# A change to a kernel

A Trainium2 kernel in Tile for eight cores. Each change is traced through the code before it is run; then its result is given, and at the end why.

## The inputs

From the reference program:

~~~python
kernel_name = 'mk_seq_postln_d1_jaxref_r4_aea2b0'
~~~

The reference program's inputs, by name, type and shape, before any split over the cores:

~~~text
L0_attn_x: bfloat16 [8, 512, 256]
L0_attn_w_down_q: bfloat16 [128, 256]
L0_attn_w_down_kv: bfloat16 [128, 256]
L0_attn_w_up_q: bfloat16 [1024, 128]
L0_attn_w_up_k: bfloat16 [1024, 128]
L0_attn_w_up_v: bfloat16 [1024, 128]
L0_attn_w_out: bfloat16 [256, 1024]
L0_attn_ln_scale: bfloat16 [256]
L0_attn_ln_bias: bfloat16 [256]
L0_ffn_w1_w: bfloat16 [1024, 256]
L0_ffn_w1_s: bfloat16 [1024]
L0_ffn_w2_w: bfloat16 [1024, 256]
L0_ffn_w2_s: bfloat16 [1024]
L0_ffn_h1_w: bfloat16 [1024, 1024]
L0_ffn_h1_s: bfloat16 [1024]
L0_ffn_h2_w: bfloat16 [1024, 1024]
L0_ffn_h2_s: bfloat16 [1024]
L0_ffn_w3_w: bfloat16 [256, 1024]
L0_ffn_w3_s: bfloat16 [256]
~~~

## The kernel

This version passes the check below.

~~~python
import numpy as np
import ml_dtypes
from contextlib import ExitStack
from concourse import mybir
BF = mybir.dt.bfloat16
FP16 = mybir.dt.float16
F32 = mybir.dt.float32
AF = mybir.ActivationFunctionType
OP = mybir.AluOpType
AX = mybir.AxisListType
CORES = ("core_a", "core_b", "hbm")
def input_shard_spec():
    return {
        "L0_attn_x": (CORES, None, None),
    }
def _tables():
    bf = ml_dtypes.bfloat16
    ident = np.eye(128, dtype=np.float32)
    sel = np.zeros((128, 128), np.float32)
    sel[0, :] = 1.0
    sel[64, :] = 1.0
    inv = 1.0 / 10000.0 ** (np.arange(0, 64, 2, dtype=np.float32) / 64)
    ang = np.outer(np.arange(512, dtype=np.float32), inv)
    full_c = np.concatenate([np.cos(ang), np.cos(ang)], -1)[:, ::2]
    full_s = np.concatenate([np.sin(ang), np.sin(ang)], -1)[:, ::2]
    freq = (np.arange(128) % 64) // 2
    cos = full_c.T[freq]
    sin = full_s.T[freq] * np.where(np.arange(128) % 2 == 0, -1.0, 1.0)[:, None]
    a = np.concatenate([ident, 2.0 * ident, sel], 1).astype(bf)
    b = np.concatenate([cos, sin, ident], 1).astype(np.float16)
    return a, b
def kernel(tc, ins, outs):
    nc = tc.nc
    out = outs[0]
    x = ins["L0_attn_x"]
    EPS = 1e-5
    tabA, tabB = _tables()
    tA = nc.inline_tensor(tabA, name="tabA")
    tB = nc.inline_tensor(tabB, name="tabB")
    ET = mybir.EngineType
    with ExitStack() as es:
        cst = es.enter_context(tc.sbuf_pool(name="cst", bufs=1))
        wk = es.enter_context(tc.sbuf_pool(name="wk", bufs=2))
        psx = es.enter_context(tc.psum_pool(name="psx", bufs=1))
        psum_stack = ExitStack()
        pse = psum_stack.enter_context(tc.psum_pool(name="pse", bufs=3))
        psv = psum_stack.enter_context(tc.psum_pool(name="psv", bufs=1))
        def etile(dt=F32):
            return pse.tile([128, 2, 512 if dt == F32 else 1024], dt, tag="e", name="e")
        def vtile(n=512, dt=F32):
            return psv.tile([128, n], dt, tag="v", name="v")
        def xtile(n=512, dt=F32):
            return psx.tile([128, n], dt, tag="x", name="x")
        consts = cst.tile([128, 384], BF, name="consts")
        ident, ident2, sel = [consts[:, i * 128:(i + 1) * 128] for i in range(3)]
        x_sb = cst.tile([128, 4, 256], BF, name="x_sb")
        tab = cst.tile([128, 1152], FP16, name="tab")
        cosT, sinT, ident16 = tab[:, 0:512], tab[:, 512:1024], tab[:, 1024:1152]
        wd = cst.tile([128, 2, 256], BF, name="wd")
        rowsL = cst.tile([4, 128], BF, name="rowsL")
        rows = cst.tile([32, 128], BF, name="rows")
        wT = {nm: cst.tile([128, 1024], BF, name="wT_" + nm) for nm in "qkv"}
        wTs = cst.tile([128, 2, 256], BF, name="wTs")
        wgO = cst.tile([128, 8, 256], BF, name="wgO")
        wgA = cst.tile([128, 2, 2, 1024], BF, name="wgA")
        wgB = cst.tile([128, 8, 8, 128], BF, name="wgB")
        wgC = cst.tile([128, 8, 8, 128], BF, name="wgC")
        wg3 = cst.tile([128, 8, 256], BF, name="wg3")
        s3 = cst.tile([128, 256], BF, name="s3")
        def row(ap):
            return ap.rearrange("(a b) -> a b", b=128)
        es.enter_context(tc.manual_schedule())
        x_r = x[0].rearrange("(c p) f -> p c f", p=128)
        nc.sync.dma_start(out=x_sb[:, 0:2], in_=x_r[:, 0:2])
        nc.sync.dma_start(out=x_sb[:, 2:4], in_=x_r[:, 2:4])
        nc.scalar.dma_start(out=wd[:, 0, :], in_=ins["L0_attn_w_down_q"][:, :])
        nc.sync.dma_start(out=consts[:], in_=tA[:, :])
        nc.scalar.dma_start(out=wd[:, 1, :], in_=ins["L0_attn_w_down_kv"][:, :])
        nc.sync.dma_start(out=rowsL[0:2, :], in_=row(ins["L0_attn_ln_scale"][:]))
        nc.scalar.dma_start(out=tab[:, 1024:1152], in_=tB[:, 1024:1152])
        nc.sync.dma_start(out=rowsL[2:4, :], in_=row(ins["L0_attn_ln_bias"][:]))
        for nm in "qkv":
            nc.sync.dma_start_transpose(out=wT[nm][:], in_=ins["L0_attn_w_up_" + nm][:, :])
        for i, nm in enumerate(["w1_s", "w2_s", "h1_s", "h2_s"]):
            nc.sync.dma_start(out=rows[8 * i:8 * i + 8, :], in_=row(ins["L0_ffn_" + nm][:]))
        nc.sync.dma_start(out=s3[:], in_=ins["L0_ffn_w3_s"][:].rearrange("(o f) -> o f", o=1).broadcast_to([128, 256]))
        def load_wide(dst, nm):
            for i in range(2):
                yield lambda i=i: nc.sync.dma_start_transpose(
                    out=dst[:, 4 * i:4 * i + 4, :], in_=ins[nm][:, i * 512:(i + 1) * 512])
        def load_rows(dst, nm):
            for i in range(2):
                yield lambda i=i: nc.sync.dma_start_transpose(
                    out=dst[:, :, i * 512:(i + 1) * 512], in_=ins[nm][i * 512:(i + 1) * 512, :])
        def load_blocks(dst, nm):
            for o in range(8):
                yield lambda o=o: nc.sync.dma_start_transpose(
                    out=dst[:, o], in_=ins[nm][o * 128:(o + 1) * 128, :])
        loads = [*load_wide(wgO, "L0_attn_w_out"), *load_rows(wgA[:, 0], "L0_ffn_w1_w"),
                 *load_rows(wgA[:, 1], "L0_ffn_w2_w"), *load_wide(wg3, "L0_ffn_w3_w"),
                 *load_blocks(wgB, "L0_ffn_h1_w"), *load_blocks(wgC, "L0_ffn_h2_w")]
        def load(n):
            for f in loads[:n]:
                f()
            del loads[:n]
        every = [cst.tile([128, 8, n * 256], BF, name=f"every{i}") for i, n in enumerate((2, 1, 1))]
        def gather(dst, src, sem):
            inc = cc.remote_dma_broadcast_einops(dst, src, remote_sem=sem, repeat="R p f -> S p R f")
            cc.wait_inc(sem, inc, acquire=[dst])
        warm = cst.tile([128, 512], BF, name="warm")
        nc.vector.memset(warm[:], 0.0)
        mhalf = cst.tile([128, 4], F32, name="mhalf")
        nc.gpsimd.memset(mhalf[:], -0.5)
        one4 = cst.tile([128, 4], F32, name="one4")
        nc.gpsimd.memset(one4[:], 1.0)
        nc.gpsimd.tensor_tensor(one4[:], one4[:], mhalf[:], op=OP.pow)
        mts = [cst.tile([128, 512], BF, name=f"mt{i}") for i in range(2)]
        for m in mts:
            nc.gpsimd.memset(m[:], 0.0)
        v_sb = cst.tile([128, 4, 16, 65], BF, name="v_sb")
        nc.gpsimd.memset(v_sb[:, :, :, 64:65], 1.0)
        def rstd_of(mv, n, tag):
            t = wk.tile([128, n], F32, tag="ve" + tag, name="ve")
            nc.gpsimd.tensor_scalar(t[:], mv, EPS, None, op0=OP.add)
            r = wk.tile([128, n], F32, tag="rs" + tag, name="rs")
            nc.gpsimd.tensor_tensor(r[:], t[:], mhalf[:, 0:n], op=OP.pow)
            return r
        st = cst.tile([128, 4, 6], F32, name="st")
        mv = cst.tile([128, 4, 2], F32, name="mv")
        rs = []
        for hf in range(2):
            for c in (2 * hf, 2 * hf + 1):
                nc.vector.bn_stats(st[:, c, :], x_sb[:, c, :])
            for c in (2 * hf, 2 * hf + 1):
                nc.vector.bn_aggr(mv[:, c, :], st[:, c, :])
            rs.append(rstd_of(mv[:, 2 * hf:2 * hf + 2, 1], 2, f"a{hf}"))
        wps = etile()
        def warm_pe(n):
            for _ in range(n):
                nc.tensor.matmul(wps[:, 0, :], warm[:, 0:128], warm[:], start=True, stop=True)
        warm_pe(8)
        wdT = cst.tile([128, 2, 2, 128], BF, name="wdT")
        scl = cst.tile([128, 4], F32, name="scl")
        pt = vtile(1024, BF)
        for a in range(2):
            for b in range(2):
                o = (a * 2 + b) * 128
                nc.tensor.transpose(pt[:, o:o + 128], wd[:, a, b * 128:(b + 1) * 128], ident)
        nc.tensor.transpose(pt[:, 512:516], rowsL[:], ident[0:4, 0:4])
        nc.scalar.copy(wdT[:].rearrange("p a b f -> p (a b f)"), pt[:, 0:512])
        nc.scalar.copy(scl[:], pt[:, 512:516])
        nc.scalar.dma_start(out=tab[:, 0:1024], in_=tB[:, 0:1024])
        warm_pe(3)
        xh = cst.tile([128, 4, 256], FP16, name="xh")
        for c in range(4):
            nc.vector.tensor_scalar(xh[:, c, :], x_sb[:, c, :], mv[:, c, 0:1], rs[c // 2][:, c % 2:c % 2 + 1],
                                    op0=OP.subtract, op1=OP.mult)
        def up_swap(i):
            src = wT["qk"[i]][:, 0:256].rearrange("p (j e) -> p j e", e=2)
            dst = wTs[:, i, :].rearrange("p (j e) -> p j e", e=2)
            for e in range(2):
                nc.gpsimd.tensor_copy(dst[:, :, 1 - e], src[:, :, e])
        ph = [xtile(512, FP16), etile(FP16)[:, 0, 0:512]]
        for c in range(4):
            for d in range(2):
                nc.tensor.transpose(ph[d][:, c * 128:(c + 1) * 128], xh[:, c, d * 128:(d + 1) * 128], ident16)
        up_swap(0)
        up_swap(1)
        hT = cst.tile([128, 2, 512], FP16, name="hT")
        nc.scalar.activation(hT[:, 0, :], ph[0], AF.Identity, scale=scl[:, 0:1], bias=scl[:, 2:3])
        nc.vector.tensor_scalar(hT[:, 1, :], ph[1], scl[:, 1:2], scl[:, 3:4], op0=OP.mult, op1=OP.add)
        cT = [cst.tile([128, 512], FP16, name=f"cT{a}") for a in range(2)]
        pc = [xtile(), vtile()]
        for a in range(2):
            for d in range(2):
                nc.tensor.matmul(pc[a][:], wdT[:, a, d, :], hT[:, d, :], start=d == 0, stop=d == 1)
        nc.vector.tensor_scalar(cT[0][:], pc[0][:], 0.125, None, op0=OP.mult)
        nc.scalar.copy(cT[1][:], pc[1][:])
        qkr = [cst.tile([128, 2, 512], FP16, name=f"r{p}") for p in range(8)]
        cb = cosT.unsqueeze(1).broadcast_to([128, 2, 512])
        sb = sinT.unsqueeze(1).broadcast_to([128, 2, 512])
        AB = {}
        def proj(p, i, ps, swapped=False):
            nm = ("q", "k")[i]
            w = wTs[:, i, p * 128:(p + 1) * 128] if swapped else wT[nm][:, p * 128:(p + 1) * 128]
            nc.tensor.matmul(ps, w, cT[i][:], start=True, stop=True)
        def ab_tiles(p):
            AB[p] = [wk.tile([128, 2, 512], FP16, tag=t, name=t) for t in ("A", "B", "t1", "t2")]
        def stage_P(p, i, ps):
            if i == 0:
                ab_tiles(p)
            A, B = AB[p][0:2]
            proj(p, i, ps)
            nc.scalar.copy(A[:, i, :], ps)
            if i == 1:
                for e in range(2):
                    nc.sync.dma_start(out=B[e:128:2], in_=A[1 - e:128:2])
        def rope_t1(p):
            (nc.vector if p in (1, 2, 3, 5) else nc.gpsimd).tensor_tensor(AB[p][2][:], AB[p][0][:], cb, op=OP.mult)
        def rope_r(p):
            A, B, t1, t2 = AB[p]
            nc.gpsimd.tensor_tensor(t2[:], B[:], sb, op=OP.mult)
            nc.gpsimd.tensor_tensor(qkr[p][:], t1[:], t2[:], op=OP.add)
        load(3)
        ab_tiles(0)
        A, B, t1, t2 = AB[0]
        pAq, pBq, pAk, pBk = etile(), etile(), etile(), vtile()
        proj(0, 0, pAq[:, 0, :])
        proj(0, 0, pBq[:, 0, :], True)
        proj(0, 1, pAk[:, 0, :])
        proj(0, 1, pBk[:], True)
        nc.scalar.copy(A[:, 1, :], pAk[:, 0, :])
        nc.scalar.copy(B[:, 1, :], pBk[:])
        nc.vector.tensor_tensor(t1[:, 0, :], pAq[:, 0, :], cosT, op=OP.mult)
        nc.vector.tensor_tensor(t2[:, 0, :], pBq[:, 0, :], sinT, op=OP.mult)
        nc.vector.tensor_tensor(qkr[0][:, 0, :], t1[:, 0, :], t2[:, 0, :], op=OP.add)
        nc.vector.tensor_tensor(t1[:, 1, :], A[:, 1, :], cosT, op=OP.mult)
        nc.vector.tensor_tensor(t2[:, 1, :], B[:, 1, :], sinT, op=OP.mult)
        nc.vector.tensor_tensor(qkr[0][:, 1, :], t1[:, 1, :], t2[:, 1, :], op=OP.add)
        ab_tiles(1)
        pA, pB = etile(), etile()
        for i in range(2):
            proj(1, i, pA[:, i, :])
        for i in range(2):
            proj(1, i, pB[:, i, :], True)
        nc.scalar.copy(AB[1][0][:].rearrange("p a b -> p (a b)"), pA[:].rearrange("p a b -> p (a b)"))
        nc.scalar.copy(AB[1][1][:].rearrange("p a b -> p (a b)"), pB[:].rearrange("p a b -> p (a b)"))
        DIRECT = (0,)
        mxs = {}
        def stage_M(p, c):
            r = qkr[p]
            s = etile()
            for h in range(2):
                nc.tensor.matmul(s[:, h, :], r[h * 64:(h + 1) * 64, 0, c:512:4],
                                 r[h * 64:(h + 1) * 64, 1, :], start=True, stop=True)
            if c == 0:
                mxs[p] = wk.tile([128, 2, 4], BF, tag="mx", name="mx")
            nc.vector.tensor_reduce(mxs[p][:, :, c], s[:], axis=AX.X, op=OP.max, negate=True)
        def stage_MT(p):
            if p in DIRECT:
                return
            for h in range(2):
                nc.sync.dma_start(out=mts[p % 2][64 * h:64 * h + 1, :].rearrange("o (p c) -> o p c", c=4),
                                  in_=mxs[p][:, h, :])
        pTs = {}
        def stage_X(p, c):
            r = qkr[p]
            s = etile()
            for h in range(2):
                nc.tensor.matmul(s[:, h, :], r[h * 64:(h + 1) * 64, 0, c * 128:(c + 1) * 128],
                                 r[h * 64:(h + 1) * 64, 1, :], start=True, stop=True)
            mx = wk.tile([128, 2], F32, tag="mxd", bufs=3, name="mxd")
            nc.vector.tensor_reduce(mx[:], s[:], axis=AX.X, op=OP.max, negate=True)
            if c == 0:
                pTs[p] = wk.tile([128, 2, 4, 512], BF, tag="pT", bufs=3, name="pT")[:]
            def ex():
                pr = wk.tile([128, 2, 512], BF, tag="pr", bufs=4, name="pr")
                for h in range(2):
                    nc.scalar.activation(pr[:, h, :], s[:, h, :], AF.Exp, bias=mx[:, h:h + 1])
                nc.sync.dma_start_transpose(
                    out=pTs[p].rearrange("p h k q -> p (h k) q")[:, :, c * 128:(c + 1) * 128],
                    in_=pr[:].rearrange("p h k -> p (h k)"))
                if c == 3:
                    pTs[p] = pTs[p].rearrange("p h k q -> p k h q")
            return ex
        def stage_E(p, c, defer=False):
            r = qkr[p]
            if c == 0:
                pTs[p] = wk.tile([128, 4, 2, 512], BF, tag="pT", bufs=3, name="pT")[:]
            pT = pTs[p]
            ss = etile()
            for h in range(2):
                nc.tensor.matmul(ss[:, h, :], r[h * 64:(h + 1) * 64, 1, c * 128:(c + 1) * 128],
                                 r[h * 64:(h + 1) * 64, 0, :], start=True, stop=False)
            for h in range(2):
                nc.tensor.matmul(ss[:, h, :], sel[h * 64:(h + 1) * 64, :],
                                 mts[p % 2][h * 64:(h + 1) * 64, :], start=False, stop=True)
            def ex():
                nc.scalar.activation(pT[:, c], ss[:], AF.Exp)
            if defer:
                return ex
            ex()
        at = cst.tile([128, 4, 1024], BF, name="at")
        atT = cst.tile([128, 8, 512], BF, name="atT")
        avs = {}
        def stage_V(p, i):
            h, half = i // 2, i % 2
            hh = 2 * p + h
            if half == 0:
                avs[hh] = vtile()
            av = avs[hh][:, 0:260].rearrange("p (c f) -> p c f", c=4)
            for c in (2 * half, 2 * half + 1):
                for k in range(4):
                    nc.tensor.matmul(av[:, c, :], pTs[p][:, k, h, c * 128:(c + 1) * 128],
                                     v_sb[:, k, hh, :], start=k == 0, stop=k == 3)
        def stage_N(p, h):
            hh = 2 * p + h
            av = avs[hh][:, 0:260].rearrange("p (c f) -> p c f", c=4)
            rc = wk.tile([128, 4, 1], F32, tag="rc", name="rc")
            nc.vector.reciprocal(rc[:], av[:, :, 64:65])
            nc.vector.tensor_tensor(at[:, :, hh * 64:(hh + 1) * 64], av[:, :, 0:64],
                                    rc[:].broadcast_to([128, 4, 64]), op=OP.mult)
        def stage_AT(p):
            pa = xtile(512, BF)
            for c in range(4):
                nc.tensor.transpose(pa[:, c * 128:(c + 1) * 128], at[:, c, p * 128:(p + 1) * 128], ident)
            nc.scalar.copy(atT[:, p, :], pa[:])
        sclF = cst.tile([128, 32], F32, name="sclF")
        def share_rows():
            p = xtile(64, BF)
            nc.tensor.transpose(p[:, 0:32], rows[:], ident[0:32, 0:32])
            nc.scalar.copy(sclF[:], p[:, 0:32])
        def v_proj(c):
            for hf in range(2):
                p = (xtile if hf else vtile)()
                nc.tensor.matmul(p[:], cT[1][:, c * 128:(c + 1) * 128], wT["v"][:, hf * 512:(hf + 1) * 512],
                                 start=True, stop=True)
                nc.scalar.copy(v_sb[:, c, hf * 8:(hf + 1) * 8, 0:64], p[:].rearrange("p (h f) -> p h f", h=8))
        stage_P(2, 0, xtile()[:])
        stage_P(2, 1, vtile()[:])
        rope_t1(1)
        rope_r(1)
        x0 = [stage_X(0, c) for c in range(3)]
        stage_P(3, 0, xtile()[:])
        stage_P(3, 1, vtile()[:])
        x0[0]()
        x0.append(stage_X(0, 3))
        for f in x0[1:]:
            f()
        rope_t1(2)
        rope_r(2)
        v_proj(0)
        stage_M(1, 0)
        stage_M(1, 1)
        stage_M(1, 2)
        v_proj(1)
        stage_M(1, 3)
        stage_MT(1)
        rope_t1(3)
        rope_r(3)
        v_proj(2)
        v_proj(3)
        stage_M(2, 0)
        stage_P(4, 0, vtile()[:])
        stage_P(4, 1, xtile()[:])
        rope_t1(4)
        rope_r(4)
        stage_M(2, 1)
        share_rows()
        def P(p, i):
            return lambda: stage_P(p, i, xtile()[:])
        def rope(p):
            rope_t1(p)
            rope_r(p)
        def AT(p):
            return lambda: stage_AT(p)
        misc = {
            (1, 0): P(5, 0), (1, 1): P(5, 1), (1, 2): P(6, 0), (1, 3): P(6, 1),
            (2, 0): P(7, 0), (2, 1): AT(0), (2, 3): P(7, 1),
            (3, 1): AT(1), (4, 1): AT(2), (5, 1): AT(3), (6, 1): AT(4), (7, 1): AT(5),
        }
        t1s = {(1, 2): 5, (2, 2): 6, (3, 2): 7}
        yo, rs2 = {}, {}
        def out_proj(c, js):
            if 0 in js:
                yo[c] = xtile(256)[:] if c == 0 else ftile(tag="f")[:]
                nc.tensor.matmul(yo[c], ident2, x_sb[:, c, :], start=True, stop=False)
            for j in js:
                nc.tensor.matmul(yo[c], atT[:, j, c * 128:(c + 1) * 128], wgO[:, j, :],
                                 start=False, stop=j == 7)
        seq = [(p, c) for p in range(8) for c in range(4)]
        for p in range(1, 8):
            for i in range(4):
                s = 4 * p + i
                ex = None
                if s + 6 < len(seq):
                    ex = (stage_X if seq[s + 6][0] in DIRECT else stage_M)(*seq[s + 6])
                if p not in DIRECT:
                    stage_E(p, i)
                if ex:
                    ex()
                if i == 1 and p < 7:
                    stage_MT(p + 1)
                if i != 1:
                    load(1)
                if (p, i) in t1s:
                    rope(t1s[(p, i)])
                stage_V(p - 1, i)
                if i % 2 == 1:
                    stage_N(p - 1, i // 2)
                f = misc.get((p, i))
                if f:
                    f()
        nc.gpsimd.tensor_tensor(wg3[:], wg3[:], s3[:].unsqueeze(1).broadcast_to([128, 8, 256]), op=OP.mult)
        out_proj(0, range(6))
        psum_stack.close()
        psf = es.enter_context(tc.psum_pool(name="psf", bufs=4))
        pss = es.enter_context(tc.psum_pool(name="pss", bufs=3))
        turn = [0]
        def ftile(n=256, dt=F32, tag=None):
            if tag is None:
                tag = "fsfsfsf"[turn[0] % 7]
                turn[0] += 1
            return (psf if tag == "f" else pss).tile([128, n], dt, tag=tag, name=tag)
        cc = es.enter_context(tc.collective(
            replica_groups=[list(range(8))],
            shared_outs=[e[:] for e in every], sems=3))
        epst = cst.tile([128, 1], F32, name="epst")
        nc.gpsimd.memset(epst[:], EPS)
        scr = cst.tile([128, 1], F32, name="scr")
        nc.scalar.activation(scr[:], epst[:], AF.Sqrt)
        def rstd_act(mv, n, tag):
            sd = cst.tile([128, n], F32, name="sd" + tag)
            nc.scalar.activation(sd[:], mv, AF.Sqrt, bias=epst[:], scale=1.0)
            return sd
        def rstd_inv(sd, n, tag):
            r = cst.tile([128, n], F32, name="ri" + tag)
            nc.vector.reciprocal(r[:], sd[:])
            return r
        x1 = cst.tile([128, 4, 256], BF, name="x1")
        x1T = cst.tile([128, 2, 512], BF, name="x1T")
        mv2 = cst.tile([128, 4, 2], F32, name="mv2")
        rc7 = cst.tile([128, 4, 2, 1], F32, name="rc7")
        def tail_V(c):
            pV = ftile(130, tag="s")
            for h in range(2):
                for k in range(4):
                    nc.tensor.matmul(pV[:, h * 65:(h + 1) * 65], pTs[7][:, k, h, c * 128:(c + 1) * 128],
                                     v_sb[:, k, 14 + h, :], start=k == 0, stop=k == 3)
            pVh = pV[:].rearrange("p (h f) -> p h f", h=2)
            nc.vector.reciprocal(rc7[:, c], pVh[:, :, 64:65])
            nc.vector.tensor_tensor(at[:, c, 896:1024].rearrange("p (h f) -> p h f", h=2),
                                    pVh[:, :, 0:64], rc7[:, c].broadcast_to([128, 2, 64]), op=OP.mult)
        def tail_T(c, eng):
            pa = ftile(128, BF, tag="s")
            nc.tensor.transpose(pa[:], at[:, c, 896:1024], ident)
            eng(atT[:, 7, c * 128:(c + 1) * 128], pa[:])
        def ln_stats(c):
            s = wk.tile([128, 6], F32, tag="st2", name="st2")
            nc.vector.bn_stats(s[:], yo[c])
            nc.vector.bn_aggr(mv2[:, c, :], s[:])
        def ln_apply(c):
            nc.vector.tensor_scalar(x1[:, c, :], yo[c], mv2[:, c, 0:1], rs2[c // 2][:, c % 2:c % 2 + 1],
                                    op0=OP.subtract, op1=OP.mult)
        def x1_T(c, eng):
            px = ftile(256, BF, tag="s")
            for d in range(2):
                nc.tensor.transpose(px[:, d * 128:(d + 1) * 128], x1[:, c, d * 128:(d + 1) * 128], ident)
            eng(x1T[:, :, c * 128:(c + 1) * 128], px[:].rearrange("p (d f) -> p d f", d=2))
        tail_V(0)
        tail_V(1)
        pa = ftile(512, BF, tag="s")
        for c in range(4):
            nc.tensor.transpose(pa[:, c * 128:(c + 1) * 128], at[:, c, 768:896], ident)
        nc.vector.tensor_copy(atT[:, 6, :], pa[:])
        out_proj(1, range(6))
        tail_T(0, nc.vector.tensor_copy)
        tail_T(1, nc.vector.tensor_copy)
        tail_V(2)
        tail_V(3)
        out_proj(0, [6, 7])
        ln_stats(0)
        out_proj(1, [6, 7])
        ln_stats(1)
        tail_T(2, nc.scalar.copy)
        tail_T(3, nc.scalar.copy)
        sd2 = rstd_act(mv2[:, 0:2, 1], 2, "b")
        nc.scalar.activation(scr[:], epst[:], AF.Silu)
        rs2[0] = rstd_inv(sd2, 2, "b")
        ln_apply(0)
        ln_apply(1)
        out_proj(2, range(8))
        x1_T(0, nc.vector.tensor_copy)
        x1_T(1, nc.vector.tensor_copy)
        out_proj(3, range(8))
        ln_stats(2)
        ln_stats(3)
        rs2[1] = rstd_of(mv2[:, 2:4, 1], 2, "b")
        s1v, s2v, h1v, h2v = [sclF[:, 8 * i:8 * i + 8] for i in range(4)]
        G = wk.tile([128, 8, 512], BF, tag="pT", bufs=3, name="G")
        H1 = wk.tile([128, 8, 512], BF, tag="pT", bufs=3, name="H1")
        H2 = G
        mv3 = cst.tile([128, 4, 2], F32, name="mv3")
        y = cst.tile([128, 4, 256], BF, name="y")
        def hs(t):
            return slice(t * 256, t * 256 + 256)
        def ffn_G(t, o):
            pp = [ftile(), ftile()]
            for j in range(2):
                for d in range(2):
                    nc.tensor.matmul(pp[j][:], wgA[:, j, d, o * 128:(o + 1) * 128],
                                     x1T[:, d, hs(t)], start=d == 0, stop=d == 1)
            sa = wk.tile([128, 256], BF, tag="sa", name="sa")
            nc.scalar.activation(sa[:], pp[0][:], AF.Silu, scale=s1v[:, o:o + 1])
            nc.vector.scalar_tensor_tensor(G[:, o, hs(t)], pp[1][:], s2v[:, o:o + 1], sa[:],
                                           op0=OP.mult, op1=OP.mult)
        def ffn_H(a, b, src, dst, wg, sv):
            n = b - a
            def mm(pp, o, ks):
                for k in ks:
                    nc.tensor.matmul(pp[:, 0:n], wg[:, o, k, :], src[:, k, a:b],
                                     start=k == 0, stop=k == 7)
            def ev(pp, o):
                nc.scalar.activation(dst[:, o, a:b], pp[:, 0:n], AF.Gelu, scale=sv[:, o:o + 1])
            pps = [ftile() for _ in range(4)]
            for o in range(4):
                mm(pps[o], o, range(7))
            for o in range(4):
                mm(pps[o], o, [7])
                ev(pps[o], o)
            for o in range(4, 8):
                pp = ftile()
                mm(pp, o, range(8))
                ev(pp, o)
        yps, rs3 = {}, {}
        def ffn_w3(c):
            yt = ftile()
            yp = yt[:]
            nc.tensor.matmul(yp, ident, x1[:, c, :], start=True, stop=False)
            for k in range(8):
                nc.tensor.matmul(yp, H2[:, k, c * 128:(c + 1) * 128], wg3[:, k, :], start=False, stop=k == 7)
            yps[c] = yt
        def fin_stats(c, act=False):
            s = wk.tile([128, 6], F32, tag="st2", name="st2")
            nc.vector.bn_stats(s[:], yps[c][:])
            nc.vector.bn_aggr(mv3[:, c, :], s[:])
            if act:
                rs3[c] = rstd_inv(rstd_act(mv3[:, c, 1:2], 1, "t"), 1, "t")
            else:
                rs3[c] = rstd_of(mv3[:, c, 1:2], 1, "c")
        def fin_y(c):
            nc.vector.tensor_scalar(y[:, c, :], yps[c][:], mv3[:, c, 0:1], rs3[c][:], op0=OP.subtract, op1=OP.mult)
        def fin_out(i, c0, n):
            gather(every[i][:], y[:, c0:c0 + n, :].rearrange("p c f -> p (c f)"), cc.sems[i])
            for c in range(n):
                nc.sync.dma_start(out=out[:, (c0 + c) * 128:(c0 + c + 1) * 128, :].rearrange("r p f -> p r f"),
                                  in_=every[i][:, :, c * 256:(c + 1) * 256])
        for o in range(8):
            ffn_G(0, o)
        ln_apply(2)
        ln_apply(3)
        ffn_H(0, 256, G, H1, wgB, h1v)
        x1_T(2, nc.vector.tensor_copy)
        x1_T(3, nc.vector.tensor_copy)
        ffn_H(0, 256, H1, H2, wgC, h2v)
        ffn_G(1, 0)
        ffn_G(1, 1)
        ffn_w3(0)
        fin_stats(0)
        for o in range(2, 8):
            ffn_G(1, o)
        fin_y(0)
        ffn_w3(1)
        fin_stats(1)
        fin_y(1)
        fin_out(0, 0, 2)
        ffn_H(256, 384, G, H1, wgB, h1v)
        ffn_H(256, 384, H1, H2, wgC, h2v)
        ffn_w3(2)
        fin_stats(2)
        fin_y(2)
        fin_out(1, 2, 1)
        ffn_H(384, 512, G, H1, wgB, h1v)
        ffn_H(384, 512, H1, H2, wgC, h2v)
        nc.scalar.activation(scr[:], epst[:], AF.Sqrt)
        ffn_w3(3)
        fin_stats(3, act=True)
        fin_y(3)
        fin_out(2, 3, 1)
~~~

## The check

Each version is built for the chip and then run in the instruction-level simulator with its race detector on. The run must end, and the outputs must be finite and agree with the reference within bounds. A version can fail by a data race, a semaphore race, a deadlock, NaN or inf, wrong values, a read of memory that it has not written, or a refusal by the build. The simulator fills memory that was never written with NaN and refuses most reads of bytes that still belong to an earlier tile. Tile gives a tile its slot at its first write; tiles of one tag take their slots in the order in which the code first writes them, while other ready work may be reordered; a deadlock over slots is found when the kernel is built.

## Change 1, to the kernel above

~~~diff
--- before.py
+++ after.py
@@ -51,6 +51,9 @@
             return psv.tile([128, n], dt, tag="v", name="v")
         def xtile(n=512, dt=F32):
             return psx.tile([128, n], dt, tag="x", name="x")
+        banks = [xtile, vtile]
+        def btile(n=512, dt=F32):
+            return banks[1](n, dt)
         consts = cst.tile([128, 384], BF, name="consts")
         ident, ident2, sel = [consts[:, i * 128:(i + 1) * 128] for i in range(3)]
         x_sb = cst.tile([128, 4, 256], BF, name="x_sb")
@@ -287,7 +290,8 @@
             h, half = i // 2, i % 2
             hh = 2 * p + h
             if half == 0:
-                avs[hh] = vtile()
+                banks.reverse()
+                avs[hh] = banks[0]()
             av = avs[hh][:, 0:260].rearrange("p (c f) -> p c f", c=4)
             for c in (2 * half, 2 * half + 1):
                 for k in range(4):
@@ -298,10 +302,12 @@
             av = avs[hh][:, 0:260].rearrange("p (c f) -> p c f", c=4)
             rc = wk.tile([128, 4, 1], F32, tag="rc", name="rc")
             nc.vector.reciprocal(rc[:], av[:, :, 64:65])
-            nc.vector.tensor_tensor(at[:, :, hh * 64:(hh + 1) * 64], av[:, :, 0:64],
-                                    rc[:].broadcast_to([128, 4, 64]), op=OP.mult)
+            def mult():
+                nc.vector.tensor_tensor(at[:, :, hh * 64:(hh + 1) * 64], av[:, :, 0:64],
+                                        rc[:].broadcast_to([128, 4, 64]), op=OP.mult)
+            return mult
         def stage_AT(p):
-            pa = xtile(512, BF)
+            pa = btile(512, BF)
             for c in range(4):
                 nc.tensor.transpose(pa[:, c * 128:(c + 1) * 128], at[:, c, p * 128:(p + 1) * 128], ident)
             nc.scalar.copy(atT[:, p, :], pa[:])
@@ -345,10 +351,9 @@
         stage_P(4, 1, xtile()[:])
         rope_t1(4)
         rope_r(4)
-        stage_M(2, 1)
         share_rows()
         def P(p, i):
-            return lambda: stage_P(p, i, xtile()[:])
+            return lambda: stage_P(p, i, btile()[:])
         def rope(p):
             rope_t1(p)
             rope_r(p)
@@ -369,28 +374,34 @@
                 nc.tensor.matmul(yo[c], atT[:, j, c * 128:(c + 1) * 128], wgO[:, j, :],
                                  start=False, stop=j == 7)
         seq = [(p, c) for p in range(8) for c in range(4)]
+        LEAD = 5
+        norm = None
         for p in range(1, 8):
             for i in range(4):
                 s = 4 * p + i
                 ex = None
-                if s + 6 < len(seq):
-                    ex = (stage_X if seq[s + 6][0] in DIRECT else stage_M)(*seq[s + 6])
+                if s + LEAD < len(seq):
+                    ex = (stage_X if seq[s + LEAD][0] in DIRECT else stage_M)(*seq[s + LEAD])
+                if norm:
+                    norm()
+                    norm = None
                 if p not in DIRECT:
                     stage_E(p, i)
                 if ex:
                     ex()
-                if i == 1 and p < 7:
+                if i == 2 and p < 7:
                     stage_MT(p + 1)
-                if i != 1:
+                if i != 2:
                     load(1)
                 if (p, i) in t1s:
                     rope(t1s[(p, i)])
                 stage_V(p - 1, i)
                 if i % 2 == 1:
-                    stage_N(p - 1, i // 2)
+                    norm = stage_N(p - 1, i // 2)
                 f = misc.get((p, i))
                 if f:
                     f()
+        norm()
         nc.gpsimd.tensor_tensor(wg3[:], wg3[:], s3[:].unsqueeze(1).broadcast_to([128, 8, 256]), op=OP.mult)
         out_proj(0, range(6))
         psum_stack.close()
~~~

### Trace

**Step 1. The diff, hunk by hunk.**
- Hunk 1: adds `banks = [xtile, vtile]` and `btile`, which allocates from `banks[1]`. Tags "x" (psx, one slot) and "v" (psv, one slot), one PSUM bank each.
- Hunk 2: `stage_V` reverses `banks` at `half == 0` and takes the head's accumulator from `banks[0]`.
- Hunk 3: `stage_N` runs the reciprocal at once and returns the multiply as `mult`. `stage_AT` takes `btile(512, BF)`.
- Hunk 4: drops `stage_M(2, 1)` before the loop. `P` uses `btile()`.
- Hunk 5: `LEAD = 5` replaces 6. The pending `norm` is called after the stage_M or stage_X of the next trip. `stage_MT` moves to `i == 2`, and `load(1)` skips `i == 2`. A final `norm()` stands before the `wg3` multiply and `out_proj(0, range(6))`.

**Step 2. Names.** `banks` and `btile` are defined after `xtile` and `vtile`, before any use. Reversal is in place, so `btile` sees the current order. `mult` closes over the `av`, `rc` and `hh` of its own call, not over loop variables. `norm` is assigned in the kernel body, where the loop also reads it. No name is unbound.

**Step 3. Which bank holds which tile.** `banks` starts as [x, v].
- (1,0): reverse gives [v, x]. Head 0 goes to v. Misc P(5,0) takes `banks[1]`, which is x.
- (1,1): head 0 continues on v. P(5,1) takes x. The reciprocal is issued and mult(0) is left pending.
- (1,2): mult(0) is issued. Reverse gives [x, v]. Head 1 goes to x. P(6,0) takes v.
- (1,3): P(6,1) takes v. mult(1) is left pending.
- (2,0): mult(1) is issued, then reverse gives [v, x]; head 2 goes to v and P(7,0) to x.
Two reversals happen per p, so every even head is on v and every odd head on x, up to head 13 on x at (7,2).

**Step 4. Can a one-slot tag be claimed while a deferred read is still to be issued?** That could be a slot deadlock.
- Head 0 on v: the next v tile is P(6,0) at (1,2). mult(0) is issued at the top of (1,2), ahead of `stage_V` and of misc.
- Head 1 on x: the next x tile is P(7,0) at (2,0). mult(1) stands at the top of (2,0).
- Head 2 on v: the next is P(7,1) at (2,3), after mult(2) at (2,2).
- Head 3 on x: the next is AT(1) at (3,1), after mult(3) at (3,0).
- Middle trip, p = 4: head 6 on v is multiplied at (4,2). The next v tile is head 8 at (5,0). Head 7 on x is multiplied at (5,0), and AT(3) takes x at (5,1).
- Last: head 12 on v is multiplied at (7,2). Head 13 on x is multiplied by the trailing `norm()`, and the next x tile is `yo[0] = xtile(256)` in `out_proj(0, ...)`, written after it.
Each successor's first write stands after the last read of its predecessor, so the release can always be reached.

**Step 5. Could a misc matmul land in the accumulator's bank in mid-group?** The Trainium skill's PSUM page says that a `first_mm` matmul clears the written bits of the whole bank over its quadrants. `stage_V` uses `banks[0]` and misc uses `banks[1]`, and nothing reverses between them within a pair of trips. Inside one accumulator the chunks run one after another: `start=k == 0` to `stop=k == 3` finishes before the next c. Finished chunks keep their data, since only bits are cleared.

**Step 6. Bank conflicts from the deferred read.** mult(0) reads v on VectorE at (1,2) while TensorE fills x for head 1. These are different banks. The next TensorE writer of v, P(6,0), is a new tile in that slot and waits for the release. Two live tiles never share a bank.

**Step 7. Does `stage_AT` read `at` before the deferred multiply?** AT(p-2) is at (p,1) and needs heads 2p-4 and 2p-3. Head 2p-3 gets its reciprocal at (p-1,3) and its multiply at (p,0). For AT(0): head 1 multiplied at (2,0), transpose at (2,1). For AT(5): head 11 multiplied at (7,0), transpose at (7,1). Heads 12 and 13 fill `at[:, c, 768:896]`; their multiplies are at (7,2) and at the trailing `norm()`, and the tail's transposes of those columns come later still. No column is read before its write.

**Step 8. Is any multiply lost by overwriting `norm`?** It is assigned at i = 1 and i = 3, and consumed at i = 2, at the next i = 0, or after the loop. `if norm` is not tied to `ex`, so trips with s + 5 >= 32 consume it too. Twelve multiplies plus head 13 and the p = 1 ones make 14 heads, all covered. The `rc` tag has two slots, and each multiply precedes the next reciprocal.

**Step 9. LEAD and the statistics.** Before the loop stage_M has run for (1,0..3) and (2,0), that is up to index 8. At s = 4, index 9 is (2,1), the removed call. s = 5 and 6 give (2,2) and (2,3); s = 7 gives (3,0). At s = 26, index 31 is (7,3). Every index from 9 to 31 is covered once, without a gap. Index 9 or above never has p = 0, so `stage_M` is always chosen.

**Step 10. Is `stage_MT(p+1)` after the last column of `mxs[p+1]`?** At (1,2), s = 6 issues (2,3) before `stage_MT(2)`. At (6,2), s = 26 issues (7,3) before `stage_MT(7)`. Had it stayed at i = 1 it would have read an unwritten column; the move to `i == 2` matches. The target `mts[(p+1)%2]` was last read by `stage_E(p-1, 3)` from p = 2 on (for p = 1 no `stage_E` has read it yet), and the next reader is `stage_E(p+1, 0)`, two trips later in the code; Tile orders both. `mxs[3]` at (1,3) reuses the slot of `mxs[1]`, whose DMA was issued before the loop.

**Step 11. Inputs of stage_M.** rope(5) at (1,2) makes `qkr[5]`; stage_M(5,0) is index 20, reached at s = 15. rope(6) at (2,2) precedes index 24 at s = 19, and rope(7) at (3,2) precedes index 28 at s = 23. The `ab_tiles` calls keep their places.

**Step 12. Loads.** `loads` holds 2+2+2+2+8+8 = 24. `load(3)` plus 7 trips of 3 gives 24. wg3 is entries 6 and 7, loaded by (2,1). All transposes still leave from `nc.sync`, so no second transposing stream appears.

**Step 13. Engine queues and the etile ring.** On VectorE the order is reduce of stage_M, then mult, then later the reciprocal. The reduce waits for its own scores, whose slot among three is freed by an earlier exp or reduce, and at `c == 0` also for a slot of tag "mx", whose `stage_MT` DMAs are written in earlier trips or before the loop. That exp depends on `stage_E` matmuls already issued. The mult waits for nothing later than itself. No cycle forms. The operands of mult are as before: one PSUM input, one SBUF input, SBUF output, so the one-PSUM-input rule holds.

**Step 14. Weighing.** The riskiest new access is the deferred read of `av` in a one-slot bank that misc reuses. It closes because misc takes `banks[1]` while the head sits on `banks[0]`, and `norm()` stands ahead of `stage_V` and misc in each trip, and before `out_proj(0, range(6))` after the loop. The index arithmetic of LEAD and `stage_MT` agrees as well. The forecast is that the version will pass.

Verdict before the run: it passes the check (chance of passing: 95 in 100).

### Result

The version passed the check.

## Why change 1 passed

A near version deadlocked:

~~~text
concourse.bass_interp.DeadlockException: Deadlock detected!
Tile x_463 (needed by I-464, InstMatmult from kernel.py::190) is waiting for a slot of tag 'x' (without tag= or offset=, a tile's tag is its name) of pool 'psx' (bufs=1); all of that tag's slots are held by x_426.
If the tiles on a line above must be live at the same time, raise bufs= for their tag or give some of them another tag.
Core 0, ins I-465, InstTensorCopy from kernel.py::198 deadlocked waiting for instruction I-464, InstMatmult from kernel.py::190 to complete in instruction I-465
[cut]
~~~

From that version to this one:

~~~diff
--- before.py
+++ after.py
@@ -52,8 +52,7 @@
         def xtile(n=512, dt=F32):
             return psx.tile([128, n], dt, tag="x", name="x")
-        flip = [0]
+        banks = [xtile, vtile]
         def btile(n=512, dt=F32):
-            flip[0] ^= 1
-            return (xtile if flip[0] else vtile)(n, dt)
+            return banks[1](n, dt)
         consts = cst.tile([128, 384], BF, name="consts")
         ident, ident2, sel = [consts[:, i * 128:(i + 1) * 128] for i in range(3)]
@@ -292,5 +291,6 @@
             hh = 2 * p + h
             if half == 0:
-                avs[hh] = btile()
+                banks.reverse()
+                avs[hh] = banks[0]()
             av = avs[hh][:, 0:260].rearrange("p (c f) -> p c f", c=4)
             for c in (2 * half, 2 * half + 1):
~~~

The weakest place is the deferred multiply: `stage_N` returns `mult`, and `norm()` runs it one trip later, so a head's accumulator holds its one-slot bank across the `misc` call written between. `banks.reverse()` happens only at `half == 0`, `stage_V` takes `banks[0]` and `btile` returns `banks[1]`. So P(5,0) and P(5,1) go to x while head 0 sits on v, and v is taken again by P(6,0) at (1,2), after the multiply at the top of that trip.

The near version flipped a counter at every `btile` call. By the code, head 0 took x, P(5,0) took v, and P(5,1) at (1,1) asked for x again, while the multiply that frees x is written only in trip (1,2). The message agrees: `x_463` waits for tag 'x', bufs=1, held by `x_426`; its consumer I-465 is a copy. With the near version's four added lines counted, line 190 is the matmul of `proj` and line 198 the copy in `stage_P`; the first `stage_P` call that asks for x while it is held is P(5,1), so `x_463` is its tile and `x_426` is head 0's accumulator.

The build found this cycle, so nothing reached a chip.

The trace in hindsight. The forecast was right. Steps 3 and 4 decided it by following x and v through the trips and setting each successor's first write after the pending multiply. Step 8 is false in its count: "Twelve multiplies plus head 13 and the p = 1 ones make 14 heads" adds to 15; there are 14 `stage_N` calls, 13 multiplies run inside the loop and one in the trailing `norm()`, the p = 1 heads among them. Its conclusion that none is lost holds. The pass settles for the simulator the doubts about slot cycles, unwritten columns and `LEAD` indices. No step rested on left-out lines.

To carry over. When the last read of a PSUM tile of a one-slot tag is deferred past other allocations, list every later tile of its tag in code order and check that each first write stands after that read, or that the read does not stand behind work queued after that write; a rotation that flips on every allocation can return to the held bank too early.
